# Two-layer decoder: quantized product, routed LoRA, rotary cross-attention, gated LoRA

A Trainium2 kernel in Tile, and a series of changes to it. Each change is traced through the code, then its result is given.

The kernel adds a quantized product to x, applies a routed LoRA linear layer, then cross-attention with rotary embedding and a gated LoRA layer. Most large products use seven half-size products, formed from sums on VectorE or GpSimd and recombined from PSUM banks. Attention is a generator over 71 windows of three phases; window n writes the scores of head n + 2, exponentiates head n + 1 and attends head n, while the output projection of the previous group advances a few steps. SBUF tiles come from shared tags (`u8` 14 slots, `u4` 17, `u2` 10) and PSUM tiles from `wide` (2) and `b` (4). Tile inserts the waits; under `tc.manual_schedule` the named engines keep code order, so a slot must be released by work that does not stand behind its next writer.

## The inputs

The reference program's inputs, by name, type and shape:

~~~text
x: float32 [2, 512, 1024]
ctx_4096: float32 [2, 1024, 1024]
mask_BxSxS2_ff0: float32 [2, 512, 1024]
L0_xattn_x1_scale: float32 [1]
L0_xattn_x1_zp: float32 [1]
L0_xattn_x2_scale: float32 [1]
L0_xattn_x2_zp: float32 [1]
L0_ffn_W: float32 [1024, 1024]
L0_ffn_b: float32 [1024]
L0_ffn_A: float32 [8, 16, 1024]
L0_ffn_B: float32 [8, 1024, 16]
L0_ffn_router_W: float32 [8, 1024]
L0_ffn_router_b: float32 [8]
L1_xattn_wq: float32 [1024, 4096]
L1_xattn_wk: float32 [1024, 1024]
L1_xattn_wv: float32 [1024, 1024]
L1_xattn_wo: float32 [4096, 1024]
L1_ffn_W_up: float32 [1024, 1024]
L1_ffn_gate_w: float32 [4, 1024]
L1_ffn_expert_bias: float32 [4]
L1_ffn_lora_A: float32 [4, 8, 1024]
L1_ffn_lora_B: float32 [4, 1024, 8]
~~~

## The kernel

This version passes the check below.

~~~python
from contextlib import ExitStack
from itertools import chain
import numpy as np
import concourse.bass as bass
import concourse.tile as tile
from concourse import mybir
from concourse._compat import with_exitstack
from concourse.bass import ts
from concourse.masks import make_identity
F32 = mybir.dt.float32
BF16 = mybir.dt.bfloat16
AF = mybir.ActivationFunctionType
ALU = mybir.AluOpType
AX = mybir.AxisListType
P = 128
B, S, D = 2, 512, 1024
S2 = 1024
NH, NKV, DH = 32, 8, 128
GRP = NH // NKV
E0, R0 = 8, 16
E1, R1 = 4, 8
Q_START, Q_END = 179, S - 1
LORA_SCALING = 2.0
EPS = 1e-5
QMAX = 255.0
RND = 12582912.0
QMID = 128.0
NT = S // P
NC = D // P
NKT = S2 // P
HALF = 512
ATT_SCALE = float(np.float32(1.0) / np.sqrt(np.float32(DH)))
@with_exitstack
def decoder_kernel(
    ctx: ExitStack,
    tc: tile.TileContext,
    x_in: bass.AP,
    ctx_in: bass.AP,
    ctxT_in: bass.AP,
    maskT_in: bass.AP,
    qparams: dict,
    w0T: bass.AP,
    b0: bass.AP,
    a0T: bass.AP,
    bl0T: bass.AP,
    r0T: bass.AP,
    rb0: bass.AP,
    wq: bass.AP,
    wk: bass.AP,
    wv: bass.AP,
    wo: bass.AP,
    wupT: bass.AP,
    gaT: bass.AP,
    ebias: bass.AP,
    bl1T: bass.AP,
    cos_in: bass.AP,
    sin_in: bass.AP,
    out: bass.AP,
):
    nc = tc.nc
    const = ctx.enter_context(tc.tile_pool(name="const", bufs=1))
    sb = ctx.enter_context(tc.tile_pool(name="sb", bufs=1))
    ps = ctx.enter_context(tc.tile_pool(name="ps", bufs=2, space=bass.MemoryType.PSUM))
    dr = ctx.enter_context(tc.tile_pool(name="dr", bufs=1, space=bass.MemoryType.DRAM))
    n_tiles = [0]
    def new(shape, tag, bufs, dtype=F32):
        n_tiles[0] += 1
        return sb.tile(list(shape), dtype, tag=tag, name=f"{tag}_{n_tiles[0]}", bufs=bufs)
    def u8(shape, dtype=F32):
        return new(shape, "u8", 14, dtype)
    def u4(shape, dtype=F32):
        return new(shape, "u4", 17, dtype)
    def u2(shape, dtype=F32):
        return new(shape, "u2", 10, dtype)
    def small(shape):
        return new(shape, "small", 16)
    def ps_wide():
        n_tiles[0] += 1
        return ps.tile([P, D], F32, tag="wide", name=f"wide_{n_tiles[0]}", bufs=2)
    def ps_b(shape=(P, HALF), dtype=F32):
        n_tiles[0] += 1
        return ps.tile(list(shape), dtype, tag="b", name=f"b_{n_tiles[0]}", bufs=4)
    def ps_tr():
        return ps_b((P, 4, P))
    def spill(shape, name):
        return dr.tile(list(shape), F32, tag=name, name=name, bufs=1)
    ident = const.tile([P, P], F32, name="ident")
    make_identity(nc, ident)
    eps_t = const.tile([P, 1], F32, name="eps_t")
    nc.gpsimd.memset(eps_t, EPS)
    prefer = const.tile([P, E1], F32, name="prefer")
    for e in range(E1):
        nc.gpsimd.memset(prefer[:, e : e + 1], float(E1 - e))
    sel = const.tile([P, E0], F32, name="sel")
    nc.vector.tensor_reduce(sel, ident.rearrange("p (e r) -> p e r", r=R0), AX.X, ALU.add)
    qp = {}
    for name, ap in qparams.items():
        t = const.tile([P, 1], F32, name=f"qp_{name}")
        nc.gpsimd.dma_start(t, ap.partition_broadcast(P))
        qp[name] = t
    for side in ("x1", "x2"):
        t = const.tile([P, 1], F32, name=f"qp_inv_{side}")
        nc.vector.reciprocal(t, qp[f"{side}_scale"])
        qp[f"{side}_inv"] = t
    c_x1 = const.tile([P, 1], F32, name="c_x1")
    c_x2 = const.tile([P, 1], F32, name="c_x2")
    for c_t, side in ((c_x1, "x1"), (c_x2, "x2")):
        nc.vector.tensor_scalar(c_t, qp[f"{side}_zp"], -1.0, QMID, ALU.mult, ALU.add)
    kc2 = const.tile([P, 1], F32, name="kc2")
    nc.vector.tensor_scalar_mul(kc2, c_x2, float(D))
    s12 = const.tile([P, 1], F32, name="s12")
    nc.vector.tensor_tensor(s12, qp["x1_scale"], qp["x2_scale"], ALU.mult)
    ident_b = const.tile([P, P], BF16, name="ident_b")
    nc.vector.tensor_copy(ident_b, ident)
    ones_b = const.tile([P, P], BF16, name="ones_b")
    nc.vector.memset(ones_b, 1.0)
    rb_t = const.tile([P, E0], F32, name="rb_t")
    nc.gpsimd.dma_start(rb_t, rb0.partition_broadcast(P))
    eb_t = const.tile([P, E1], F32, name="eb_t")
    nc.gpsimd.dma_start(eb_t, ebias.partition_broadcast(P))
    r0_t = const.tile([P, NC, E0], F32, name="r0_t")
    nc.gpsimd.dma_start(r0_t, r0T.rearrange("(c p) e -> p c e", p=P))
    NGA = E1 + E1 * R1
    ga_t = const.tile([P, NC, NGA], F32, name="ga_t")
    nc.gpsimd.dma_start(ga_t, gaT.rearrange("(c p) e -> p c e", p=P))
    cos_t = [const.tile([P, HALF], F32, name="cos_t"), None]
    sin_t = [const.tile([P, HALF], F32, name="sin_t"), None]
    evac = [0]
    def copy_out(dst, src):
        evac[0] += 1
        if evac[0] % 2:
            nc.scalar.copy(dst, src)
        else:
            nc.vector.tensor_copy(dst, src)
    def moments(x_t, mv):
        stats = small([P, 2, 6])
        for i in range(2):
            nc.vector.bn_stats(stats[:, i, :], x_t[:, ts(i, HALF)])
        nc.vector.bn_aggr(mv, stats)
    def scaled(x_t, mean, rstd):
        h = u4([P, D])
        nc.vector.tensor_scalar(h, x_t, mean, rstd, ALU.subtract, ALU.mult)
        return h
    def layernorm(x_t):
        mv = small([P, 2])
        moments(x_t, mv)
        rstd = small([P, 1])
        nc.scalar.activation(rstd, mv[:, 1:2], AF.Sqrt, bias=eps_t)
        nc.vector.reciprocal(rstd, rstd)
        return scaled(x_t, mv[:, 0:1], rstd)
    def all_moments(b):
        mv, ready = small([P, NT, 2]), []
        for t in range(NT):
            moments(rows(b, t), mv[:, t, :])
            yield ready
        rstd = small([P, NT])
        nc.scalar.activation(rstd, mv[:, :, 1], AF.Sqrt, bias=eps_t)
        yield ready
        nc.vector.reciprocal(rstd, rstd)
        ready += [(mv[:, t, 0:1], rstd[:, t : t + 1]) for t in range(NT)]
        yield ready
    def quantized(dst, src, side):
        nc.vector.tensor_scalar(
            src, src, qp[f"{side}_inv"], qp[f"{side}_zp"], ALU.mult, ALU.add
        )
        nc.vector.tensor_scalar(src, src, 0.0, QMAX, ALU.max, ALU.min)
        nc.vector.tensor_scalar(dst, src, RND, RND + QMID, ALU.add, ALU.subtract)
    def transposed(src, dsts):
        tr = ps_wide().rearrange("p (i n) -> p i n", n=P)
        for i in range(NC):
            nc.tensor.transpose(tr[:, i, :], src[:, ts(i, P)], ident)
        nc.scalar.copy(dsts[0], tr[:, 0:4, :])
        nc.vector.tensor_copy(dsts[1], tr[:, 4:8, :])
    def rope(dst, acc, half, scale):
        for _ in rope_steps(dst, acc, half, scale, nc.vector):
            pass
    def rope_steps(dst, acc, half, scale, eng):
        rot = u2([P, HALF])
        nc.scalar.activation(rot[0:64, :], acc[64:128, :], AF.Copy, scale=scale)
        nc.scalar.activation(rot[64:128, :], acc[0:64, :], AF.Copy, scale=scale)
        yield
        nc.vector.scalar_tensor_tensor(
            dst, acc, scale, cos_t[half], ALU.mult, ALU.mult
        )
        eng.tensor_tensor(rot, rot, sin_t[half], ALU.mult)
        eng.tensor_tensor(dst, dst, rot, ALU.add)
    def left_sums(eng, *args):
        return last_of(left_steps(eng, *args))
    def right_sums(eng, *args):
        return last_of(right_steps(eng, *args))
    def last_of(steps):
        for result in steps:
            pass
        return result
    def left_steps(eng, a11, a12, a21, a22, fresh):
        s1 = fresh()
        eng.tensor_tensor(s1, a21, a22, ALU.add)
        yield
        s2 = fresh()
        eng.tensor_tensor(s2, s1, a11, ALU.subtract)
        yield
        eng.tensor_tensor(a21, a11, a21, ALU.subtract)
        yield
        s4 = fresh()
        eng.tensor_tensor(s4, a12, s2, ALU.subtract)
        yield [a11, a12, s4, a22, s1, s2, a21]
    def right_steps(eng, b11, b12, b21, b22, fresh):
        t1 = fresh()
        eng.tensor_tensor(t1, b12, b11, ALU.subtract)
        yield
        t2 = fresh()
        eng.tensor_tensor(t2, b22, t1, ALU.subtract)
        yield
        eng.tensor_tensor(b12, b22, b12, ALU.subtract)
        yield
        t4 = fresh()
        eng.tensor_tensor(t4, b21, t2, ALU.subtract)
        yield [b11, b21, b22, t4, t1, t2, b12]
    def seven(product, emit):
        banks = {}
        for i in (1, 2, 6, 7, 5, 4, 3):
            first = {2: 1, 4: 7, 3: 5}.get(i, i)
            if i == first:
                banks[i] = ps_b()
            acc = banks[first]
            product(i, acc, i == first)
            if i == 1:
                u, c22, c21 = u2([P, HALF]), None, None
                nc.scalar.copy(u, acc)
            elif i == 2:
                emit(0, 0, acc)
            elif i == 6:
                nc.vector.tensor_tensor(u, u, acc, ALU.add)
            elif i == 7:
                c22 = u2([P, HALF])
                nc.vector.tensor_tensor(c22, u, acc, ALU.add)
            elif i == 5:
                nc.vector.tensor_tensor(c22, c22, acc, ALU.add)
                emit(1, 1, c22)
            elif i == 4:
                c21 = u2([P, HALF])
                nc.vector.tensor_tensor(c21, u, acc, ALU.add)
                emit(1, 0, c21)
            else:
                nc.vector.tensor_tensor(u, u, acc, ALU.add)
                emit(0, 1, u)
            yield
    def seven_onto(product, place, order=(1, 6, 2, 7, 5, 4, 3)):
        banks = {}
        for i in order:
            first = {2: 1, 4: 7, 3: 5}.get(i, i)
            if i == first:
                banks[i] = ps_b()
            acc = banks[first]
            product(i, acc, i == first)
            if i == 1:
                u = u2([P, HALF])
                nc.scalar.copy(u, acc)
            elif i == 6:
                nc.vector.tensor_tensor(u, u, acc, ALU.add)
            else:
                c = place(*{2: (0, 0), 7: (1, 1), 5: (1, 1), 4: (1, 0), 3: (0, 1)}[i])
                nc.vector.tensor_tensor(c, c, acc, ALU.add)
                if i != 2 and i != 7:
                    nc.gpsimd.tensor_tensor(c, c, u, ALU.add)
            yield
    def pair(a, b):
        for _ in range(2):
            next(a)
            yield
            next(b)
            yield
        yield from a
        yield from b
    def weave(main, side, every, skip=0):
        for i, _ in enumerate(main):
            if i >= skip and (i - skip) % every == 0:
                next(side, None)
    def advance(stretches, n):
        for _ in range(n):
            next(stretches)
    def accumulate(acc, pairs, start):
        for k, (lhsT, rhs) in enumerate(pairs):
            nc.tensor.matmul(
                acc,
                lhsT,
                rhs,
                start=start and k == 0,
                stop=k == len(pairs) - 1,
                skip_group_check=True,
            )
    def quad_weights(dram, q):
        raw = []
        for mh in range(2):
            for ch in range(2):
                w = u4([P, 4, 256])
                nc.sync.dma_start(w, dram[q, mh, ch])
                raw.append(w)
        return quad_sums(raw)
    def quad_sums(raw):
        return left_sums(nc.vector, *raw, lambda: u4([P, 4, 256]))
    x = [None] * B
    def rows(b, t):
        return x[b][t // 2][:, t % 2, :]
    def halves():
        return [u8([P, 2, D]) for _ in range(2)]
    kT_d = [[spill([P, S2], f"kT{b}_{g}") for g in range(NKV)] for b in range(B)]
    v_d = [[spill([P, NKT, 256], f"v{b}_{g}") for g in range(NKV // 2)] for b in range(B)]
    x_d = [[spill([P, 2, D], f"x{b}_{i}") for i in range(2)] for b in range(B)]
    q_d = [[spill([P, S], f"q{b}_{hd}") for hd in range(NH)] for b in range(B)]
    wo_d = [{i: spill([P, 2, HALF], f"wo{g}_{i}") for i in (4, 5, 6, 7)} for g in range(NKV)]
    def context_quarter(b, ch, kh, queue):
        t = u8([P, 4, HALF])
        queue.dma_start(
            t,
            ctxT_in[b, ts(ch, 4 * P), ts(kh, HALF)].rearrange("(c p) n -> p c n", p=P),
        )
        return t
    def context_sums(quarters):
        return right_sums(nc.vector, *quarters, lambda: u8([P, 4, HALF]))
    def quantized_product(b):
        x[b] = halves()
        for t in range(NT):
            nc.sync.dma_start(rows(b, t), x_in[b, ts(t, P), :])
        q2 = [u8([P, 4, D], BF16) for _ in range(2)]
        for k in range(NKT):
            c_t = u4([P, D])
            nc.sync.dma_start(c_t, ctx_in[b, ts(k, P), :])
            quantized(q2[k // 4][:, k % 4, :], c_t, "x2")
            if k % 2:
                yield
        x1T = u8([P, NC, S], BF16)
        rsum, l1s = [], []
        def turned(t):
            tr = ps_wide().bitcast(BF16)[:, 0 : NC * P].rearrange("p (c n) -> p c n", c=NC)
            for c in range(NC):
                nc.tensor.transpose(tr[:, c, :], l1s[t][:, ts(c, P)], ident_b)
            copy_out(x1T[:, :, ts(t, P)], tr)
        for t in range(NT):
            h = layernorm(rows(b, t))
            l1 = u2([P, D], BF16)
            quantized(l1, h, "x1")
            r = small([P, 1])
            nc.scalar.activation(h, l1, AF.Copy, accum_out=r)
            nc.vector.tensor_scalar(r, r, c_x2, None, ALU.mult)
            rsum.append(r)
            l1s.append(l1)
            if t > 1:
                turned(t - 2)
            yield
        turned(NT - 2)
        yield
        turned(NT - 1)
        cs = ps_wide()
        for n in range(2):
            for k in range(NKT):
                nc.tensor.matmul(
                    cs[:, ts(n, HALF)],
                    ones_b,
                    q2[k // 4][:, k % 4, ts(n, HALF)],
                    start=(k == 0),
                    stop=(k == NKT - 1),
                )
        csum = u4([P, D])
        nc.vector.tensor_scalar(csum, cs, kc2, c_x1, ALU.add, ALU.mult)
        yield
        for t in range(NT):
            acc = ps_wide()
            for n in range(2):
                for c in range(NC):
                    nc.tensor.matmul(
                        acc[:, ts(n, HALF)],
                        x1T[:, c, ts(t, P)],
                        q2[c // 4][:, c % 4, ts(n, HALF)],
                        start=(c == 0),
                        stop=(c == NC - 1),
                    )
            y = u4([P, D])
            nc.vector.scalar_tensor_tensor(y, acc, rsum[t], csum, ALU.add, ALU.add)
            xs = rows(b, t)
            nc.vector.scalar_tensor_tensor(xs, y, s12, xs, ALU.mult, ALU.add)
            yield
    def keys(b, q, ctx_ops, w):
        def group(m):
            def product(i, acc, start):
                accumulate(
                    acc,
                    [(w[i - 1][:, c, ts(m, P)], ctx_ops[i - 1][:, c, :]) for c in range(4)],
                    start,
                )
            def emit(i, j, src):
                dst = u2([P, HALF]) if (i, j) == (0, 0) else src
                rope(dst, src, j, 1.0)
                nc.sync.dma_start(kT_d[b][4 * q + 2 * i + m][:, ts(j, HALF)], dst)
            return seven(product, emit)
        return group(0), group(1)
    def values(b, q, ctx_ops, w):
        def blocks(kp):
            def product(i, acc, start):
                for n in range(2):
                    accumulate(
                        acc[:, ts(n, 256)],
                        [
                            (ctx_ops[i - 1][:, c, ts(2 * kp + n, P)], w[i - 1][:, c, :])
                            for c in range(4)
                        ],
                        start and n == 0,
                    )
            def emit(i, j, src):
                if (i, j) == (0, 0):
                    dst = u2([P, HALF])
                    nc.scalar.copy(dst, src)
                    src = dst
                nc.sync.dma_start(
                    v_d[b][2 * q + i][:, 4 * j + 2 * kp : 4 * j + 2 * kp + 2, :],
                    src.rearrange("p (k n) -> p k n", k=2),
                )
            return seven(product, emit)
        return blocks(0), blocks(1)
    def transposed_norm(b, places, ready=None):
        h = None
        for t in range(NT + 1):
            ahead = None
            if t < NT:
                ahead = scaled(rows(b, t), *ready[t]) if ready else layernorm(rows(b, t))
            if t:
                transposed(h, [places[j][t - 1] for j in range(2)])
            h = ahead
            yield
    def normed(b, tile, n, ready=None):
        if n == 2:
            hs = [tile([P, 4, S]) for _ in range(2)]
            quarters = [[hs[ch][:, :, ts(th, 256)] for ch in range(2)] for th in range(2)]
        else:
            quarters = [[tile([P, 4, 256]) for _ in range(2)] for _ in range(2)]
        steps = transposed_norm(
            b,
            [[quarters[t // 2][j][:, :, ts(t % 2, P)] for t in range(NT)] for j in range(2)],
            ready,
        )
        return quarters, steps
    def token_sums(quarters, fresh):
        return left_sums(
            nc.vector, quarters[0][0], quarters[0][1], quarters[1][0], quarters[1][1], fresh
        )
    def chunk(quarters, c, t):
        return quarters[t // 2][c // 4][:, c % 4, ts(t % 2, P)]
    def matrix(dram, tile, n):
        parts = []
        for i in range(4 // n):
            quarters = []
            for ch in range(2):
                for nh in range(2):
                    t = tile([P, n, HALF])
                    nc.sync.dma_start(
                        t,
                        dram[4 * P * ch + n * P * i : 4 * P * ch + n * P * (i + 1), ts(nh, HALF)].rearrange(
                            "(c p) n -> p c n", p=P
                        ),
                    )
                    quarters.append(t)
            parts.append(right_sums(nc.vector, *quarters, lambda: tile([P, n, HALF])))
        return lambda i, c: parts[c // n][i - 1][:, c % n, :]
    def linear(b, h_ops, w_ops, tT, bl):
        def blocks(s):
            lora = {2: (0, 0), 4: (1, 0), 5: (1, 1), 3: (2, 1)}
            def product(i, acc, start):
                pairs = [
                    (h_ops[i - 1][:, c, ts(s, P)], w_ops(i, c))
                    for c in range(4)
                ]
                if i in lora:
                    th, nh = lora[i]
                    pairs.append((tT()[th][:, ts(s, P)], bl[:, ts(nh, HALF)]))
                accumulate(acc, pairs, start)
            return seven_onto(
                product,
                lambda i, j: rows(b, 2 * i + s)[:, ts(j, HALF)],
                (1, 2, 6, 7, 5, 4, 3),
            )
        return pair(blocks(0), blocks(1))
    def split_tokens(tT, diff):
        nc.vector.tensor_tensor(diff, tT[:, 0:256], tT[:, 256:S], ALU.subtract)
        return tT[:, 0:256], tT[:, 256:S], diff
    def routed(b, quarters, a_t, b_t, result):
        for t in range(NT):
            nc.gpsimd.tensor_tensor(rows(b, t), rows(b, t), b_t, ALU.add)
        qm = small([P, 2, NC])
        for j in range(2):
            cs = slice(4 * j, 4 * j + 4)
            nc.vector.tensor_reduce(
                qm[:, 0, cs], quarters[0][j][:, :, Q_START:], AX.X, ALU.add
            )
            nc.vector.tensor_reduce(
                qm[:, 1, cs], quarters[1][j][:, :, : Q_END - 256], AX.X, ALU.add
            )
        nc.vector.tensor_tensor(qm[:, 0, :], qm[:, 0, :], qm[:, 1, :], ALU.add)
        nc.vector.tensor_scalar_mul(qm[:, 0, :], qm[:, 0, :], 1.0 / (Q_END - Q_START))
        yield
        yield
        racc = ps_b()
        for c in range(NC):
            nc.tensor.matmul(
                racc[:, :E0],
                qm[:, 0, c : c + 1].to_broadcast([P, P]),
                r0_t[:, c, :],
                start=(c == 0),
                stop=(c == NC - 1),
            )
        lg = small([P, E0])
        nc.vector.tensor_tensor(lg, racc[:, :E0], rb_t, ALU.add)
        nmx = small([P, 1])
        nc.vector.tensor_reduce(nmx, lg, AX.X, ALU.max, negate=True)
        ssum = small([P, 1])
        nc.scalar.activation(lg, lg, AF.Exp, bias=nmx, accum_out=ssum)
        nc.vector.reciprocal(ssum, ssum)
        nc.vector.tensor_tensor(lg, lg, sel, ALU.mult)
        rt = small([P, 1])
        nc.vector.tensor_reduce(rt, lg, AX.X, ALU.add)
        nc.vector.tensor_scalar(rt, rt, ssum, LORA_SCALING, ALU.mult, ALU.mult)
        yield
        yield
        yield
        tacc = ps_b()
        for th in range(2):
            for c in range(NC):
                nc.tensor.matmul(
                    tacc[:, ts(th, 256)],
                    a_t[:, c, :],
                    quarters[th][c // 4][:, c % 4, :],
                    start=(c == 0),
                    stop=(c == NC - 1),
                )
        tT, diff = u2([P, S]), u2([P, 256])
        nc.vector.tensor_scalar(tT, tacc, rt, None, ALU.mult)
        result[b] = split_tokens(tT, diff)
        yield
    def queries(q, h_ops, w, later=None):
        def head(m):
            def product(i, acc, start):
                accumulate(
                    acc,
                    [(w[i - 1][:, c, ts(m, P)], h_ops[i - 1][:, c, :]) for c in range(4)],
                    start,
                )
            def finish(i, j, src):
                dst = u2([P, HALF]) if (i, j) == (0, 0) else src
                eng = nc.vector if later is None else nc.gpsimd
                yield from rope_steps(dst, src, 0, ATT_SCALE, eng)
                nc.sync.dma_start(q_d[j][4 * q + 2 * i + m], dst)
            def emit(i, j, src):
                steps = finish(i, j, src)
                next(steps)
                if later is None:
                    next(steps, None)
                else:
                    later.append(steps)
            return seven(product, emit)
        return head(0), head(1)
    def output_sums(g):
        raw = []
        for kh in range(2):
            t = u8([P, 2, 2, HALF])
            nc.sync.dma_start(
                t,
                wo[ts(2 * g + kh, 2 * P), :].rearrange("(i p) (j n) -> p j i n", p=P, j=2),
            )
            raw.append(t)
        sums = u8([P, 2, 2, HALF])
        places = iter([sums[:, 0], sums[:, 1], raw[1][:, 0]])
        ops = right_sums(
            nc.vector, raw[0][:, 0], raw[0][:, 1], raw[1][:, 0], raw[1][:, 1], lambda: next(places)
        )
        for i in (4, 5, 6, 7):
            nc.sync.dma_start(wo_d[g][i], ops[i - 1])
    def output_operand(g, i):
        t = u4([P, 2, HALF])
        if i < 4:
            kh, nh = {1: (0, 0), 2: (1, 0), 3: (1, 1)}[i]
            nc.sync.dma_start(
                t,
                wo[ts(2 * g + kh, 2 * P), ts(nh, HALF)].rearrange("(i p) n -> p i n", p=P),
            )
        else:
            nc.sync.dma_start(t, wo_d[g][i])
        return t
    def over_partitions(src, op, negate=False):
        src = src.rearrange("p (q t) -> p t q", t=NT)
        tr = ps_wide()[:, 0:HALF].rearrange("p (t q) -> p t q", t=NT)
        for t in range(NT):
            nc.tensor.transpose(tr[:, t, :], src[:, t, :], ident)
        r = small([P, NT])
        nc.vector.tensor_reduce(r, tr, AX.X, op, negate=negate)
        return r
    def to_row(col):
        n_tiles[0] += 1
        row = dr.tile([S], F32, tag="row", name=f"row_{n_tiles[0]}", bufs=8)
        nc.scalar.dma_start(row.rearrange("(p t) -> p t", t=NT), col)
        return row
    def from_row(row):
        t = u2([P, S])
        nc.scalar.dma_start(t, row.partition_broadcast(P))
        return t
    mask = [None] * 4
    class Head:
        def __init__(self, n, kv, oT):
            self.b, self.hd = n // NH, n % NH
            self.kT, self.v = kv
            self.oT = oT
            self.qT = u2([P, S])
            nc.sync.dma_start(self.qT, q_d[self.b][self.hd])
            self.e = []
        def scores(self, j):
            if j % 2 == 0:
                self.e.append(u8([P, 4, S]))
            sc = ps_wide()
            for n in range(2):
                nc.tensor.matmul(
                    sc[:, ts(n, HALF)],
                    self.kT[:, ts(2 * j + n, P)],
                    self.qT,
                    start=True,
                    stop=True,
                )
            if self.hd == 0:
                mask[j] = u4([P, 2, S])
                nc.sync.dma_start(
                    mask[j],
                    maskT_in[self.b, ts(j, 2 * P), :].rearrange("(k p) q -> p k q", p=P),
                )
            js = slice(2 * (j % 2), 2 * (j % 2) + 2)
            nc.vector.tensor_tensor(
                self.e[j // 2][:, js, :], sc.rearrange("p (k q) -> p k q", k=2), mask[j], ALU.add
            )
        def tree(self):
            e = self.e
            m = self.m = u4([P, 2, S])
            nc.vector.tensor_tensor(m, e[0][:, 0:2, :], e[0][:, 2:4, :], ALU.max)
            yield
            nc.vector.tensor_tensor(m, m, e[1][:, 0:2, :], ALU.max)
            yield
            nc.vector.tensor_tensor(m, m, e[1][:, 2:4, :], ALU.max)
            yield
            nc.vector.tensor_tensor(m[:, 0, :], m[:, 0, :], m[:, 1, :], ALU.max)
            yield
        def turn_maximum(self):
            self.nmx = over_partitions(self.m[:, 0, :], ALU.max, True)
            self.nmx = to_row(self.nmx)
        def turn_sum(self):
            den = over_partitions(self.d[:, 0, :], ALU.add)
            nc.vector.reciprocal(den, den)
            self.den = to_row(den)
        def place_maximum(self):
            self.nmf = ps_b()
            nc.scalar.copy(self.nmf, self.nmx)
        def exponential(self, j):
            e = self.e[j]
            nc.vector.tensor_tensor(
                e, e, self.nmf.unsqueeze(1).to_broadcast([P, 4, S]), ALU.add
            )
            nc.scalar.activation(e, e, AF.Exp)
            if j == 0:
                d = self.d = u4([P, 2, S])
                nc.gpsimd.tensor_tensor(d, e[:, 0:2, :], e[:, 2:4, :], ALU.add)
            else:
                d = self.d
                nc.gpsimd.tensor_tensor(d, d, e[:, 0:2, :], ALU.add)
                nc.gpsimd.tensor_tensor(d, d, e[:, 2:4, :], ALU.add)
                nc.gpsimd.tensor_tensor(d[:, 0, :], d[:, 0, :], d[:, 1, :], ALU.add)
        def attend(self, j):
            if j == 0:
                self.acc = ps_b()
            for k in range(4 * j, 4 * j + 4):
                nc.tensor.matmul(
                    self.acc,
                    self.v[:, k, :],
                    self.e[j][:, k % 4, :],
                    start=(k == 0),
                    stop=(k == NKT - 1),
                )
            if j:
                nc.scalar.copy(self.oT, self.acc)
        def normalize(self):
            nc.gpsimd.tensor_tensor(self.oT, self.oT, self.den, ALU.mult)
    def projection(b, o_ops, w_ops):
        for s in range(2):
            def product(i, acc, start):
                accumulate(
                    acc,
                    [(o_ops[i - 1][:, h, ts(s, P)], w_ops[i][:, h, :]) for h in range(2)],
                    start,
                )
            yield from seven_onto(product, lambda i, j: rows(b, 2 * i + s)[:, ts(j, HALF)])
    def attention(extra):
        total = B * NH
        heads, outs, kv = {}, {}, {}
        stretches = iter(())
        def rotate():
            for rotation in extra["later"]:
                next(rotation, None)
            extra["later"].clear()
        def begin(n):
            if n >= total:
                return
            gg = n // GRP
            if gg not in kv:
                b, g = gg // NKV, gg % NKV
                kT = u4([P, S2])
                nc.sync.dma_start(kT, kT_d[b][g])
                v = u4([P, NKT, DH])
                nc.sync.dma_start(v, v_d[b][g // 2][:, :, ts(g % 2, DH)])
                kv[gg] = kT, v
                outs[gg] = u8([P, GRP, S])
            heads[n] = Head(n, kv[gg], outs[gg][:, n % GRP, :])
        begin(0)
        for n in range(-2, total + GRP + 1):
            new, mid, old = heads.get(n + 2), heads.get(n + 1), heads.get(n)
            begin(n + 3)
            if new:
                for j in range(4):
                    new.scores(j)
            yield
            if n - 1 in heads:
                heads.pop(n - 1).normalize()
            if n == GRP - 1 or n == NH:
                x[n // NH] = halves()
                for t, d in zip(x[n // NH], x_d[n // NH]):
                    nc.sync.dma_start(t, d)
            if GRP <= n <= total and n % GRP == 0:
                oT = outs.pop(n // GRP - 1)
                sums = u8([P, 3, 2, 256])
                places = iter(range(3))
                o_ops = left_sums(
                    nc.gpsimd,
                    oT[:, 0:2, 0:256],
                    oT[:, 2:4, 0:256],
                    oT[:, 0:2, 256:S],
                    oT[:, 2:4, 256:S],
                    lambda: sums[:, next(places)],
                )
                following = n // GRP - 1, o_ops
            tree = new.tree() if new else iter(())
            k = (n - 1) % GRP
            if n > GRP and k == 0:
                gg, o_ops = following
                stretches = projection(gg // NKV, o_ops, dict(w_ops))
            for _ in range(3 + k % 2 if n > GRP else 0):
                next(stretches, None)
                next(tree, None)
            if n > GRP and gg + 1 < B * NKV:
                for i in {2: (1, 6, 2), 3: (7, 5, 4, 3)}.get(k, ()):
                    w_ops[i] = output_operand((gg + 1) % NKV, i)
            for _ in range(extra.pop(n, 0)):
                for _ in range(2):
                    next(tree, None)
                next(extra["products"])
            if n == GRP:
                w_ops = {i: output_operand(0, i) for i in (1, 6, 2, 7, 5, 4, 3)}
            for _ in tree:
                pass
            rotate()
            yield
            if mid:
                mid.place_maximum()
            if old:
                old.turn_sum()
                old.attend(0)
            elif new:
                new.turn_maximum()
            if mid:
                mid.exponential(0)
            if old:
                old.den = from_row(old.den)
                if new:
                    new.turn_maximum()
            if mid:
                mid.exponential(1)
            if new:
                new.nmx = from_row(new.nmx)
            if old:
                old.attend(1)
            yield
    def gated(quarters):
        zT, diff = u2([P, S]), u2([P, 256])
        gaccs = ps_wide().rearrange("p (t n) -> p t n", t=NT)
        for t in range(NT):
            for c in range(NC):
                nc.tensor.matmul(
                    gaccs[:, t, :NGA],
                    chunk(quarters, c, t),
                    ga_t[:, c, :],
                    start=(c == 0),
                    stop=(c == NC - 1),
                )
            yield
        zs = []
        for t in range(NT):
            gacc = gaccs[:, t, :]
            lg = small([P, E1])
            nc.vector.tensor_tensor(lg, gacc[:, :E1], eb_t, ALU.add)
            mx = small([P, 1])
            nc.vector.tensor_reduce(mx, lg, AX.X, ALU.max)
            nc.vector.tensor_scalar(lg, lg, mx, None, ALU.is_equal)
            nc.vector.tensor_tensor(lg, lg, prefer, ALU.mult)
            nc.vector.tensor_reduce(mx, lg, AX.X, ALU.max)
            nc.vector.tensor_scalar(lg, lg, mx, None, ALU.is_equal)
            if t % 2 == 0:
                z2 = u2([P, 2, P])
                nc.gpsimd.memset(z2, 0.0)
            z = z2[:, t % 2]
            nc.vector.tensor_tensor(
                z[:, : E1 * R1].rearrange("p (e r) -> p e r", r=R1),
                gacc[:, E1:NGA].rearrange("p (e r) -> p e r", r=R1),
                lg.unsqueeze(2).to_broadcast([P, E1, R1]),
                ALU.mult,
            )
            zs.append(z)
        yield
        tr = ps_tr()
        for t, z in enumerate(zs):
            nc.tensor.transpose(tr[:, t, :], z, ident)
        nc.vector.tensor_copy(zT, tr.rearrange("p t n -> p (t n)"))
        yield split_tokens(zT, diff)
    ctx.enter_context(tc.manual_schedule(engines={mybir.EngineType.PE}))
    wk_raw = [[u4([P, 4, 256]) for _ in range(4)] for _ in range(2)]
    ctx_raw = [u8([P, 4, HALF]) for _ in range(4)]
    def load_weight(q, mh, ch):
        nc.sync.dma_start(wk_raw[q][2 * mh + ch], wk[q, mh, ch])
    def load_context(queue, ch, kh, cs):
        queue.dma_start(
            ctx_raw[2 * ch + kh][:, cs, :],
            ctxT_in[0, ts(ch, 4 * P), ts(kh, HALF)].rearrange("(c p) n -> p c n", p=P)[:, cs, :],
        )
    for c in range(4):
        cs = slice(c, c + 1)
        nc.sync.dma_start(wk_raw[0][0][:, cs, :], wk[0, 0, 0][:, cs, :])
        load_context(nc.scalar, 0, 0, cs)
    load_weight(0, 0, 1)
    load_context(nc.scalar, 1, 0, slice(0, 2))
    load_context(nc.sync, 1, 0, slice(2, 4))
    load_weight(1, 0, 0)
    load_weight(1, 0, 1)
    nc.sync.dma_start(cos_t[0], cos_in[:, 0:HALF])
    nc.sync.dma_start(sin_t[0], sin_in[:, 0:HALF])
    for ch in range(2):
        load_weight(0, 1, ch)
        load_context(nc.sync, ch, 1, slice(0, 4))
    late = u4([P, 2, HALF])
    nc.sync.dma_start(late[:, 0, :], cos_in[:, HALF:S2])
    nc.sync.dma_start(late[:, 1, :], sin_in[:, HALF:S2])
    cos_t[1], sin_t[1] = late[:, 0, :], late[:, 1, :]
    for ch in range(2):
        load_weight(1, 1, ch)
    ctx_ops = [ctx_raw[0], ctx_raw[2]] + [None] * 5
    w = [wk_raw[q][0:2] + [None] * 5 for q in range(2)]
    first = [keys(0, q, ctx_ops, w[q]) for q in range(2)]
    with tc.manual_schedule(engines={mybir.EngineType.DVE}):
        rights = right_steps(nc.vector, *ctx_raw, lambda: u8([P, 4, HALF]))
        lefts = left_steps(nc.vector, *wk_raw[0], lambda: u4([P, 4, 256]))
        advance(rights, 2)
        advance(lefts, 2)
        for g in first[0]:
            next(g)
        next(first[0][0])
        next(rights)
        next(lefts)
        next(first[0][1])
        w[0][:] = next(lefts)
        ctx_ops[:] = next(rights)
        for _ in range(2):
            for g in first[1]:
                next(g)
    w[1][:] = quad_sums(wk_raw[1])
    side = chain(quantized_product(0), quantized_product(1))
    for b in range(B):
        if b == 1:
            ctx_raw = [context_quarter(1, ch, kh, nc.scalar) for ch in range(2) for kh in range(2)]
            w = quad_weights(wk, 0)
            ctx_ops = context_sums(ctx_raw)
        for i, stage in enumerate((keys, keys, values, values)):
            if b == 0 and i < 2:
                main = chain(*first[i])
            else:
                main = pair(*stage(b, i % 2, ctx_ops, w))
            weave(main, side, 2, 8 if b == 0 and i == 0 else 0)
            if i < 3 and (b, i) != (0, 0):
                w = quad_weights((wk, wv)[(i + 1) // 2], (i + 1) % 2)
            if i == 1 and b == 1:
                for _ in side:
                    pass
                ab_t = u8([P, 2, D])
                a_t, b_t = ab_t[:, 0].rearrange("p (c m) -> p c m", c=NC), ab_t[:, 1]
                nc.sync.dma_start(a_t, a0T.rearrange("(c p) m -> p c m", p=P))
                nc.gpsimd.dma_start(b_t, b0.partition_broadcast(P))
                tT = [None] * B
                hs, steps = normed(0, u8, 2)
                side = chain(steps, routed(0, hs, a_t, b_t, tT))
    for _ in side:
        pass
    def eights():
        places = (t[:, 2 * i : 2 * i + 2, :] for t in (u8([P, 4, S]), u8([P, 4, S])) for i in range(2))
        return lambda: next(places).rearrange("p c (i n) -> p (c i) n", i=2)
    hb = [[], []]
    def query_norm(b):
        hb[b] = [u8([P, 4, S]) for _ in range(2)]
        return transposed_norm(
            b, [[hb[b][j][:, :, ts(t, P)] for t in range(NT)] for j in range(2)]
        )
    bl_t = u8([P, D])
    nc.sync.dma_start(bl_t, bl0T)
    w_ops = matrix(w0T, u4, 2)
    for b in range(B):
        main = linear(b, token_sums(hs, eights()), w_ops, lambda: tT[b], bl_t)
        if b == 0:
            hs, steps = normed(1, u8, 2)
            side = chain(steps, routed(1, hs, a_t, b_t, tT))
        else:
            side = query_norm(0)
        weave(main, side, 1 + b, 3)
        for _ in side:
            pass
    def put_away(b):
        for t, d in zip(x[b], x_d[b]):
            nc.sync.dma_start(d, t)
    put_away(0)
    w = [quad_weights(wq, 0), quad_weights(wq, 1)]
    side = query_norm(1)
    h_ops = [hb[0][0], hb[0][1]] + [None] * 5
    early = [head for q in range(2) for head in queries(q, h_ops, w[q])]
    for _ in range(2):
        for head in early:
            next(head)
            next(side, None)
    put_away(1)
    h_ops[:] = right_sums(
        nc.vector, hb[0][0], hb[1][0], hb[0][1], hb[1][1], lambda: u8([P, 4, HALF])
    )
    later = []
    for q in range(NH // 4):
        heads = (
            early[2 * q : 2 * q + 2]
            if q < 2
            else queries(q, h_ops, w, later if q == NH // 4 - 1 else None)
        )
        main = chain(*heads) if q < 2 else pair(*heads)
        for g in ((0,), (1,), (2,), (3,), (4,), (5,), (6, 7), ())[q]:
            output_sums(g)
        if q < NH // 4 - 1:
            for _ in main:
                pass
            if q > 0:
                w = quad_weights(wq, q + 1)
    extra = {-2: 3, -1: 3, 0: 2, 1: 2, 2: 2, 3: 1, 4: 1}
    steps = attention({**extra, "products": main, "later": later})
    stats = all_moments(0)
    last = {"zT": [None] * B, "w": [None] * 7, "h": [None] * 7}
    def turn_away():
        last["ready"] = next(stats)
        put_away(0)
        hs = [u8([P, 4, S]) for _ in range(2)]
        last["hs"] = [[hs[ch][:, :, ts(th, 256)] for ch in range(2)] for th in range(2)]
    def fetch_half(i):
        last["rows"] = u8([P, 2, D])
        nc.sync.dma_start(last["rows"], x_d[0][i])
    def scale_row(t):
        mean, rstd = last["ready"][t]
        r = last["rows"][:, t % 2, :]
        nc.vector.tensor_scalar(r, r, mean, rstd, ALU.subtract, ALU.mult)
    def turn_row(t):
        transposed(
            last["rows"][:, t % 2, :],
            [last["hs"][t // 2][j][:, :, ts(t % 2, P)] for j in range(2)],
        )
    def fetch_weight(i, ch, nh):
        t = last["w"][i - 1] = u8([P, 4, HALF])
        nc.sync.dma_start(
            t,
            wupT[ts(ch, 4 * P), ts(nh, HALF)].rearrange("(c p) n -> p c n", p=P),
        )
    def fetch_rows():
        x[0] = halves()
        for t, d in zip(x[0], x_d[0]):
            nc.sync.dma_start(t, d)
    def begin_map():
        hs = last["hs"]
        last["h"][:2] = hs[0]
        last["gates"] = gated(hs)
    hooks = {(42, 0): [lambda: next(stats)], (42, 1): [turn_away]}
    for t in range(NT):
        hooks[(38 + t, 1)] = [lambda: next(stats)]
    for i in range(2):
        n = 44 + 4 * i
        hooks[(n, 2)] = [lambda i=i: fetch_half(i)]
        hooks[(n + 1, 1)] = [lambda i=i: scale_row(2 * i)]
        hooks[(n + 2, 1)] = [lambda i=i: turn_row(2 * i), lambda i=i: scale_row(2 * i + 1)]
        hooks[(n + 3, 1)] = [lambda i=i: turn_row(2 * i + 1)]
    hooks[(61, 2)] = [
        lambda: fetch_weight(1, 0, 0),
        lambda: fetch_weight(2, 1, 0),
        fetch_rows,
        begin_map,
    ]
    hooks[(62, 1)] = [lambda: advance(last["gates"], 4)]
    hooks[(62, 2)] = [
        lambda: next(last["gates"]),
        lambda: fetch_weight(7, 0, 1),
        lambda: fetch_weight(3, 1, 1),
    ]
    with tc.manual_schedule(
        engines={
            mybir.EngineType.DVE,
            mybir.EngineType.Activation,
            mybir.EngineType.Pool,
        }
    ):
        for i in range(3 * (B * NH + 2)):
            next(steps)
            n, phase = divmod(i, 3)
            for act in hooks.get((n - 2, phase), ()):
                act()
            if (n - 2, phase) == (63, 1):
                zTs = [next(last["gates"]), None]
                h_ops, parts = last["h"], last["w"]
                w_ops = lambda i, c: parts[i - 1][:, c, :]
                bl_t = u4([P, D])
                nc.sync.dma_start(bl_t, bl1T)
                main = linear(0, h_ops, w_ops, lambda: zTs[0], bl_t)
                advance(main, 2)
    h_ops[:] = token_sums(last["hs"], lambda: u4([P, 4, 256]))
    for _ in range(2):
        next(steps)
    parts[:] = right_sums(
        nc.vector, parts[0], parts[6], parts[1], parts[2], lambda: u8([P, 4, HALF])
    )
    advance(main, 5)
    for _ in steps:
        pass
    hs, norms = normed(1, u4, 4)
    gates = gated(hs)
    def turned_and_gated():
        next(norms)
        yield
        next(norms)
        yield
        for _ in range(3):
            next(norms)
            next(gates)
            yield
        next(gates)
        yield
        next(gates)
        yield
    side = turned_and_gated()
    weave(main, side, 1)
    for _ in side:
        pass
    for t in range(NT):
        nc.sync.dma_start(out[0, ts(t, P), :], rows(0, t))
    main = linear(1, token_sums(hs, lambda: u4([P, 4, 256])), w_ops, lambda: zTs[1], bl_t)
    advance(main, 2)
    zTs[1] = next(gates)
    for _ in main:
        pass
    for t in range(NT):
        nc.sync.dma_start(out[1, ts(t, P), :], rows(1, t))
def rope_tables():
    inv = (1.0 / np.float32(10000.0) ** (np.arange(0, DH, 2, dtype=np.float32) / DH)).astype(
        np.float32
    )
    ang = np.arange(S2, dtype=np.float32)[None, :] * inv[:, None]
    cos, sin = np.cos(ang), np.sin(ang)
    return (
        np.ascontiguousarray(np.concatenate([cos, cos]), np.float32),
        np.ascontiguousarray(np.concatenate([-sin, sin]), np.float32),
    )
def kernel(**inputs):
    import concourse.bacc as bacc
    from concourse.bass_utils import run_bass_kernel_spmd
    a = {k: np.asarray(v) for k, v in inputs.items()}
    cos, sin = rope_tables()
    lora1 = np.zeros((P, D), np.float32)
    lora1[: E1 * R1] = a["L1_ffn_lora_B"].transpose(0, 2, 1).reshape(E1 * R1, D)
    def by_quad(w):
        n = w.shape[1] // HALF
        return w.reshape(2, 4, P, n, 2, HALF // 2).transpose(3, 4, 0, 2, 1, 5)
    given = {
        "x_in": a["x"],
        "ctx_in": a["ctx_4096"],
        "ctxT_in": a["ctx_4096"].transpose(0, 2, 1),
        "maskT_in": a["mask_BxSxS2_ff0"].transpose(0, 2, 1),
        "x1_scale": a["L0_xattn_x1_scale"],
        "x1_zp": a["L0_xattn_x1_zp"],
        "x2_scale": a["L0_xattn_x2_scale"],
        "x2_zp": a["L0_xattn_x2_zp"],
        "w0T": a["L0_ffn_W"].T,
        "b0": a["L0_ffn_b"],
        "a0T": a["L0_ffn_A"].reshape(E0 * R0, D).T,
        "bl0T": a["L0_ffn_B"].transpose(0, 2, 1).reshape(E0 * R0, D),
        "r0T": a["L0_ffn_router_W"].T,
        "rb0": a["L0_ffn_router_b"],
        "wq": by_quad(a["L1_xattn_wq"]),
        "wk": by_quad(a["L1_xattn_wk"]),
        "wv": by_quad(a["L1_xattn_wv"]),
        "wo": a["L1_xattn_wo"],
        "wupT": a["L1_ffn_W_up"].T,
        "gaT": np.concatenate(
            [a["L1_ffn_gate_w"].T, a["L1_ffn_lora_A"].reshape(E1 * R1, D).T], axis=1
        ),
        "ebias": a["L1_ffn_expert_bias"],
        "bl1T": lora1,
        "cos_in": cos,
        "sin_in": sin,
    }
    nc = bacc.Bacc("TRN2", target_bir_lowering=False, num_devices=1)
    arrays, aps = {}, {}
    for name, arr in given.items():
        arr = np.ascontiguousarray(arr)
        arrays[f"in_{name}_dram"] = arr
        aps[name] = nc.dram_tensor(
            f"in_{name}_dram", arr.shape, mybir.dt.from_np(arr.dtype), kind="ExternalInput"
        ).ap()
    qparams = {k: aps.pop(k) for k in ("x1_scale", "x1_zp", "x2_scale", "x2_zp")}
    y = nc.dram_tensor("out_0_dram", (B, S, D), F32, kind="ExternalOutput").ap()
    with tile.TileContext(nc) as tc:
        decoder_kernel(tc, qparams=qparams, out=y, **aps)
    r = run_bass_kernel_spmd(nc, [arrays], core_ids=[0])
    return r.results[0]["out_0_dram"]
~~~

## The check

Each version is built for the chip and then run in the instruction-level simulator with its race detector on. The run must end, and the outputs must be finite and agree with the reference within bounds. A version can fail by a data race (a PSUM bank conflict among them), a semaphore race, a deadlock, NaN or inf, wrong values, a read of memory that it has not written, or a refusal by the build. The simulator fills memory that was never written with NaN and refuses most reads of bytes that still belong to an earlier tile. Tile gives a tile its slot at its first write; tiles of one tag take their slots in the order in which the code first writes them, while other ready work may be reordered; a deadlock over slots is found when the kernel is built.

## Change 1, to the kernel above

~~~diff
--- before.py
+++ after.py
@@ -172,9 +172,9 @@
         nc.scalar.copy(dsts[0], tr[:, 0:4, :])
         nc.vector.tensor_copy(dsts[1], tr[:, 4:8, :])
     def rope(dst, acc, half, scale):
-        for _ in rope_steps(dst, acc, half, scale, nc.vector):
+        for _ in rope_steps(dst, acc, half, scale):
             pass
-    def rope_steps(dst, acc, half, scale, eng):
+    def rope_steps(dst, acc, half, scale):
         rot = u2([P, HALF])
         nc.scalar.activation(rot[0:64, :], acc[64:128, :], AF.Copy, scale=scale)
         nc.scalar.activation(rot[64:128, :], acc[0:64, :], AF.Copy, scale=scale)
@@ -182,8 +182,8 @@
         nc.vector.scalar_tensor_tensor(
             dst, acc, scale, cos_t[half], ALU.mult, ALU.mult
         )
-        eng.tensor_tensor(rot, rot, sin_t[half], ALU.mult)
-        eng.tensor_tensor(dst, dst, rot, ALU.add)
+        nc.vector.tensor_tensor(rot, rot, sin_t[half], ALU.mult)
+        nc.vector.tensor_tensor(dst, dst, rot, ALU.add)
     def left_sums(eng, *args):
         return last_of(left_steps(eng, *args))
     def right_sums(eng, *args):
@@ -545,8 +545,7 @@
                 )
             def finish(i, j, src):
                 dst = u2([P, HALF]) if (i, j) == (0, 0) else src
-                eng = nc.vector if later is None else nc.gpsimd
-                yield from rope_steps(dst, src, 0, ATT_SCALE, eng)
+                yield from rope_steps(dst, src, 0, ATT_SCALE)
                 nc.sync.dma_start(q_d[j][4 * q + 2 * i + m], dst)
             def emit(i, j, src):
                 steps = finish(i, j, src)
@@ -758,12 +757,12 @@
                 w_ops = {i: output_operand(0, i) for i in (1, 6, 2, 7, 5, 4, 3)}
             for _ in tree:
                 pass
-            rotate()
             yield
             if mid:
                 mid.place_maximum()
             if old:
                 old.turn_sum()
+                rotate()
                 old.attend(0)
             elif new:
                 new.turn_maximum()
@@ -779,6 +778,7 @@
                 new.nmx = from_row(new.nmx)
             if old:
                 old.attend(1)
+            rotate()
             yield
     def gated(quarters):
         zT, diff = u2([P, S]), u2([P, 256])
@@ -950,7 +950,7 @@
                 pass
             if q > 0:
                 w = quad_weights(wq, q + 1)
-    extra = {-2: 3, -1: 3, 0: 2, 1: 2, 2: 2, 3: 1, 4: 1}
+    extra = {-2: 3, -1: 2, 0: 2, 1: 2, 2: 2, 3: 2, 4: 1}
     steps = attention({**extra, "products": main, "later": later})
     stats = all_moments(0)
     last = {"zT": [None] * B, "w": [None] * 7, "h": [None] * 7}
@@ -994,12 +994,8 @@
         hooks[(n + 1, 1)] = [lambda i=i: scale_row(2 * i)]
         hooks[(n + 2, 1)] = [lambda i=i: turn_row(2 * i), lambda i=i: scale_row(2 * i + 1)]
         hooks[(n + 3, 1)] = [lambda i=i: turn_row(2 * i + 1)]
-    hooks[(61, 2)] = [
-        lambda: fetch_weight(1, 0, 0),
-        lambda: fetch_weight(2, 1, 0),
-        fetch_rows,
-        begin_map,
-    ]
+    hooks[(60, 2)] = [lambda: fetch_weight(1, 0, 0), lambda: fetch_weight(2, 1, 0)]
+    hooks[(61, 2)] = [fetch_rows, begin_map]
     hooks[(62, 1)] = [lambda: advance(last["gates"], 4)]
     hooks[(62, 2)] = [
         lambda: next(last["gates"]),
~~~

The change runs every rope on VectorE, moves `rotate()` later in each window, respreads the `extra` product steps, and fetches two `wupT` quarters at `(60, 2)`. Two things are to be checked: whether the fourteen `u8` slots hold those quarters together with head 63's `e` tiles when its scores are written, and whether the deferred ropes release their `u2` slots and `b` banks before earlier-queued work needs them.

Hooks run after their phase, so both `fetch_weight` tiles are first written before window 61's scores, and tiles of one tag keep code order. By then `u8` holds `x[1]` (2), `last["hs"]` (2), group 14's output and `sums` (2), group 15's output (1), `e` of heads 61 and 62 (4) and the quarters (2): 13. Head 63's first `e` tile is the fourteenth; its second, at `j` = 2, finds no slot.

That mask addition stops VectorE, which keeps code order. The products for `j` = 2 and 3 then fill both `wide` slots unread. TensorE goes on in code order to `old.turn_sum()`, whose transposes need a `wide` slot, with `old.attend(0)` behind them. Only head 61's attends could free `u8` slots now. The addition waits for the attend, the attend for the transposes, the transposes for the addition.

The ropes end in window 4: `b` peaks at four banks, `u2` at seven tiles, and a `rotate()` in each window empties `later`. They hold nothing at window 61, where the build deadlocks.

Verdict: it deadlocks.

Result: the version deadlocked.

~~~text
DeadlockException: Deadlock detected!
Tile u8_2280_9761 (needed by I-9765, InstTensorTensor from kernel.py::631) is waiting for a slot of tag 'u8' of pool 'sb' (bufs=14); all of that tag's slots are held by u8_1561_7055, u8_1562_7056, u8_1817_8014, u8_1818_8015, u8_2083_9028, u8_2180_9390, u8_2225_9562, u8_2228_9571, u8_2250_9650, u8_2253_9659, u8_2256_9669, u8_2275_9748, u8_2276_9750, u8_2277_9752.
Tile wide_2288_9790 (needed by I-9791, InstMatmult from kernel.py::590) is waiting for a slot of tag 'wide' of pool 'ps' (bufs=2); all of that tag's slots are held by wide_2281_9762, wide_2282_9766.
If the tiles on a line above must be live at the same time, raise bufs= for their tag or give some of them another tag.
  line 1120, in kernel: with tile.TileContext(nc) as tc:
~~~

## Change 2, to the kernel above

~~~diff
--- before.py
+++ after.py
@@ -758,15 +758,16 @@
                 w_ops = {i: output_operand(0, i) for i in (1, 6, 2, 7, 5, 4, 3)}
             for _ in tree:
                 pass
-            rotate()
             yield
             if mid:
                 mid.place_maximum()
             if old:
                 old.turn_sum()
-                old.attend(0)
             elif new:
                 new.turn_maximum()
+            rotate()
+            if old:
+                old.attend(0)
             if mid:
                 mid.exponential(0)
             if old:
~~~

The change moves `rotate()` from the end of the tree phase to the next phase, after `turn_sum` or `turn_maximum` and before `attend(0)`. Two things are to be checked: whether `place_maximum` can get a `b` bank while accumulators of ropes in `later` are still unread, and whether the ten `u2` slots suffice, in first-write order, with each `rot` held longer.

Of the four emits per head only `emit(0, 0, acc)` gives a rope a PSUM source; the others pass `c22`, `c21` or `u`, whose bank VectorE has already read. Under `pair` the two such emits fall in windows -2 and -1. In window -2 `mid` is `None`, so no `nmf` is placed. In window -1 the second head's bank is unread, product 7 keeps one for product 4, product 6's has been added, and `nmf` makes three of four. The fullest is window 2: products 7 and 5, `nmf` and `self.acc`, four, none of them held for `rotate()`.

For `u2` the fullest point is window 0 before `rotate()`: one `qT`, one `nmx`, two `u`, `c22`, `c21` and two `rot`, eight of ten. `place_maximum` then releases `nmx` and `rotate()` four more, before `from_row` writes `den` and the next `nmx`. Windows -2 and -1 reach five and six, `dst` included.

ScalarE and VectorE read the accumulators; GpSimd's part touches only SBUF, and the Trainium skill's PSUM page bars GpSimd from PSUM. Every slot is released by earlier code.

Verdict: it passes the check.

Result: the version passed the check.

## Change 3, to the kernel above

~~~diff
--- before.py
+++ after.py
@@ -172,9 +172,9 @@
         nc.scalar.copy(dsts[0], tr[:, 0:4, :])
         nc.vector.tensor_copy(dsts[1], tr[:, 4:8, :])
     def rope(dst, acc, half, scale):
-        for _ in rope_steps(dst, acc, half, scale, nc.vector):
+        for _ in rope_steps(dst, acc, half, scale):
             pass
-    def rope_steps(dst, acc, half, scale, eng):
+    def rope_steps(dst, acc, half, scale):
         rot = u2([P, HALF])
         nc.scalar.activation(rot[0:64, :], acc[64:128, :], AF.Copy, scale=scale)
         nc.scalar.activation(rot[64:128, :], acc[0:64, :], AF.Copy, scale=scale)
@@ -182,8 +182,8 @@
         nc.vector.scalar_tensor_tensor(
             dst, acc, scale, cos_t[half], ALU.mult, ALU.mult
         )
-        eng.tensor_tensor(rot, rot, sin_t[half], ALU.mult)
-        eng.tensor_tensor(dst, dst, rot, ALU.add)
+        nc.vector.tensor_tensor(rot, rot, sin_t[half], ALU.mult)
+        nc.vector.tensor_tensor(dst, dst, rot, ALU.add)
     def left_sums(eng, *args):
         return last_of(left_steps(eng, *args))
     def right_sums(eng, *args):
@@ -545,8 +545,7 @@
                 )
             def finish(i, j, src):
                 dst = u2([P, HALF]) if (i, j) == (0, 0) else src
-                eng = nc.vector if later is None else nc.gpsimd
-                yield from rope_steps(dst, src, 0, ATT_SCALE, eng)
+                yield from rope_steps(dst, src, 0, ATT_SCALE)
                 nc.sync.dma_start(q_d[j][4 * q + 2 * i + m], dst)
             def emit(i, j, src):
                 steps = finish(i, j, src)
@@ -758,12 +757,12 @@
                 w_ops = {i: output_operand(0, i) for i in (1, 6, 2, 7, 5, 4, 3)}
             for _ in tree:
                 pass
-            rotate()
             yield
             if mid:
                 mid.place_maximum()
             if old:
                 old.turn_sum()
+                rotate()
                 old.attend(0)
             elif new:
                 new.turn_maximum()
@@ -779,6 +778,7 @@
                 new.nmx = from_row(new.nmx)
             if old:
                 old.attend(1)
+            rotate()
             yield
     def gated(quarters):
         zT, diff = u2([P, S]), u2([P, 256])
@@ -950,7 +950,7 @@
                 pass
             if q > 0:
                 w = quad_weights(wq, q + 1)
-    extra = {-2: 3, -1: 3, 0: 2, 1: 2, 2: 2, 3: 1, 4: 1}
+    extra = {-2: 3, -1: 2, 0: 2, 1: 2, 2: 2, 3: 2, 4: 1}
     steps = attention({**extra, "products": main, "later": later})
     stats = all_moments(0)
     last = {"zT": [None] * B, "w": [None] * 7, "h": [None] * 7}
@@ -959,18 +959,15 @@
         put_away(0)
         hs = [u8([P, 4, S]) for _ in range(2)]
         last["hs"] = [[hs[ch][:, :, ts(th, 256)] for ch in range(2)] for th in range(2)]
-    def fetch_half(i):
-        last["rows"] = u8([P, 2, D])
-        nc.sync.dma_start(last["rows"], x_d[0][i])
+    def fetch_row(t):
+        r = last["row"] = u4([P, D])
+        nc.sync.dma_start(r, x_d[0][t // 2][:, t % 2, :])
     def scale_row(t):
         mean, rstd = last["ready"][t]
-        r = last["rows"][:, t % 2, :]
+        r = last["row"]
         nc.vector.tensor_scalar(r, r, mean, rstd, ALU.subtract, ALU.mult)
     def turn_row(t):
-        transposed(
-            last["rows"][:, t % 2, :],
-            [last["hs"][t // 2][j][:, :, ts(t % 2, P)] for j in range(2)],
-        )
+        transposed(last["row"], [last["hs"][t // 2][j][:, :, ts(t % 2, P)] for j in range(2)])
     def fetch_weight(i, ch, nh):
         t = last["w"][i - 1] = u8([P, 4, HALF])
         nc.sync.dma_start(
@@ -988,18 +985,12 @@
     hooks = {(42, 0): [lambda: next(stats)], (42, 1): [turn_away]}
     for t in range(NT):
         hooks[(38 + t, 1)] = [lambda: next(stats)]
-    for i in range(2):
-        n = 44 + 4 * i
-        hooks[(n, 2)] = [lambda i=i: fetch_half(i)]
-        hooks[(n + 1, 1)] = [lambda i=i: scale_row(2 * i)]
-        hooks[(n + 2, 1)] = [lambda i=i: turn_row(2 * i), lambda i=i: scale_row(2 * i + 1)]
-        hooks[(n + 3, 1)] = [lambda i=i: turn_row(2 * i + 1)]
-    hooks[(61, 2)] = [
-        lambda: fetch_weight(1, 0, 0),
-        lambda: fetch_weight(2, 1, 0),
-        fetch_rows,
-        begin_map,
-    ]
+        hooks[(43 + 3 * t, 2)] = [lambda t=t: fetch_row(t)]
+        hooks[(45 + 3 * t, 1)] = [lambda t=t: scale_row(t)]
+        hooks[(46 + 3 * t, 1)] = [lambda t=t: turn_row(t)]
+    hooks[(59, 2)] = [lambda: fetch_weight(1, 0, 0)]
+    hooks[(60, 2)] = [lambda: fetch_weight(2, 1, 0)]
+    hooks[(61, 2)] = [fetch_rows, begin_map]
     hooks[(62, 1)] = [lambda: advance(last["gates"], 4)]
     hooks[(62, 2)] = [
         lambda: next(last["gates"]),
~~~

The change puts all ropes on VectorE, delays `rotate()`, respreads `extra`, fetches normalization rows singly into `u4`, and fetches two `wupT` quarters at `(59, 2)` and `(60, 2)`. Two things are to be checked: whether `u4` has a slot for each `last["row"]` beside the attention tiles, and whether the fourteen `u8` slots hold the quarters beside the `sums`, `outs` and `e` tiles written next.

In `u4` attention keeps four `mask`, seven `w_ops`, `d`, `m` and three of `kT` and `v`: 16. When the next pair loads, the old `kT` is a fourth, but `m` is not yet written. `turn_row(t)` at `(46 + 3 * t, 1)` precedes `fetch_row(t + 1)` at `(46 + 3 * t, 2)`, so one row lives at a time: 17 of 17.

In window 60 `u8` holds `x[1]` (2), `last["hs"]` (2), group 13's output and `sums` (2), group 14's output, six `e` tiles and one quarter: 14. Group 14's `sums` waits only for group 13's last products, which release two. Group 15's output follows, head 60's `e` tiles go, and the second quarter makes 13. Head 63's first `e` takes the last slot; its second has none.

VectorE stops at that `j` = 2 addition, so both `wide` slots stay unread. `old.turn_sum()` needs one, and on TensorE it stands before head 61's attends, the next work that releases `u8`. Addition, attend and transposes wait in a circle.

Verdict: it deadlocks.

Result: the version deadlocked.

~~~text
DeadlockException: Deadlock detected!
Tile u8_2282_9765 (needed by I-9769, InstTensorTensor from kernel.py::631) is waiting for a slot of tag 'u8' of pool 'sb' (bufs=14); all of that tag's slots are held by u8_1561_7055, u8_1562_7056, u8_1817_8014, u8_1818_8015, u8_2084_9020, u8_2182_9394, u8_2227_9566, u8_2230_9575, u8_2251_9652, u8_2253_9656, u8_2256_9665, u8_2259_9675, u8_2278_9754, u8_2279_9756.
Tile wide_2290_9794 (needed by I-9795, InstMatmult from kernel.py::590) is waiting for a slot of tag 'wide' of pool 'ps' (bufs=2); all of that tag's slots are held by wide_2283_9766, wide_2284_9770.
If the tiles on a line above must be live at the same time, raise bufs= for their tag or give some of them another tag.
  line 1115, in kernel: with tile.TileContext(nc) as tc:
~~~

## Change 4, to the kernel above

~~~diff
--- before.py
+++ after.py
@@ -172,9 +172,9 @@
         nc.scalar.copy(dsts[0], tr[:, 0:4, :])
         nc.vector.tensor_copy(dsts[1], tr[:, 4:8, :])
     def rope(dst, acc, half, scale):
-        for _ in rope_steps(dst, acc, half, scale, nc.vector):
+        for _ in rope_steps(dst, acc, half, scale):
             pass
-    def rope_steps(dst, acc, half, scale, eng):
+    def rope_steps(dst, acc, half, scale):
         rot = u2([P, HALF])
         nc.scalar.activation(rot[0:64, :], acc[64:128, :], AF.Copy, scale=scale)
         nc.scalar.activation(rot[64:128, :], acc[0:64, :], AF.Copy, scale=scale)
@@ -182,8 +182,8 @@
         nc.vector.scalar_tensor_tensor(
             dst, acc, scale, cos_t[half], ALU.mult, ALU.mult
         )
-        eng.tensor_tensor(rot, rot, sin_t[half], ALU.mult)
-        eng.tensor_tensor(dst, dst, rot, ALU.add)
+        nc.vector.tensor_tensor(rot, rot, sin_t[half], ALU.mult)
+        nc.vector.tensor_tensor(dst, dst, rot, ALU.add)
     def left_sums(eng, *args):
         return last_of(left_steps(eng, *args))
     def right_sums(eng, *args):
@@ -545,8 +545,7 @@
                 )
             def finish(i, j, src):
                 dst = u2([P, HALF]) if (i, j) == (0, 0) else src
-                eng = nc.vector if later is None else nc.gpsimd
-                yield from rope_steps(dst, src, 0, ATT_SCALE, eng)
+                yield from rope_steps(dst, src, 0, ATT_SCALE)
                 nc.sync.dma_start(q_d[j][4 * q + 2 * i + m], dst)
             def emit(i, j, src):
                 steps = finish(i, j, src)
@@ -758,12 +757,12 @@
                 w_ops = {i: output_operand(0, i) for i in (1, 6, 2, 7, 5, 4, 3)}
             for _ in tree:
                 pass
-            rotate()
             yield
             if mid:
                 mid.place_maximum()
             if old:
                 old.turn_sum()
+                rotate()
                 old.attend(0)
             elif new:
                 new.turn_maximum()
@@ -779,6 +778,7 @@
                 new.nmx = from_row(new.nmx)
             if old:
                 old.attend(1)
+            rotate()
             yield
     def gated(quarters):
         zT, diff = u2([P, S]), u2([P, 256])
@@ -950,7 +950,7 @@
                 pass
             if q > 0:
                 w = quad_weights(wq, q + 1)
-    extra = {-2: 3, -1: 3, 0: 2, 1: 2, 2: 2, 3: 1, 4: 1}
+    extra = {-2: 3, -1: 2, 0: 2, 1: 2, 2: 2, 3: 2, 4: 1}
     steps = attention({**extra, "products": main, "later": later})
     stats = all_moments(0)
     last = {"zT": [None] * B, "w": [None] * 7, "h": [None] * 7}
~~~

The change runs every rope on VectorE, calls `rotate()` after `turn_sum` and again at each window's end, and moves one product step in `extra` from window -1 to window 3. Two things are to be checked: whether the four `b` banks cover pending product accumulators beside `nmf` and `self.acc`, and whether the ten `u2` slots cover the deferred `rot` and `dst` tiles in first-write order.

The product steps now run 3, 2, 2, 2, 2, 2, 1 over windows -2 to 4, fourteen as `pair` yields. Only `emit(0, 0, acc)` leaves a PSUM bank unread for a rope. In window -1 that is the second head's bank; product 6's has been added, `nmf` is placed, and no `attend` exists yet, so the closing `rotate()` reads the bank with two held. In window 0 products 7 and 5 keep banks for products 4 and 3, beside `nmf` and `self.acc`: exactly four. Window 1 finishes both on VectorE; windows 2 and 3 hold three.

In `u2`, windows -2 and -1 reach six when the closing `rotate()` writes `dst`. Window 1 holds `qT`, `nmx`, two `u`, `c21` and two `rot`: seven. Window 3 holds `qT`, `nmx`, `u`, `c22`, `c21` and two `rot`: seven. From window 0 the first `rotate()` releases the deferred `rot` and `dst` tiles before `from_row` writes `den` and `nmx`.

Ten slots exceed seven, and each release comes from earlier code, so the engines in code order never wait on themselves.

Verdict: it passes the check.

Result: the version passed the check.

## Change 5, on top of change 4

~~~diff
--- before.py
+++ after.py
@@ -959,18 +959,15 @@
         put_away(0)
         hs = [u8([P, 4, S]) for _ in range(2)]
         last["hs"] = [[hs[ch][:, :, ts(th, 256)] for ch in range(2)] for th in range(2)]
-    def fetch_half(i):
-        last["rows"] = u8([P, 2, D])
-        nc.sync.dma_start(last["rows"], x_d[0][i])
+    def fetch_row(t):
+        r = last["row"] = u4([P, D])
+        nc.sync.dma_start(r, x_d[0][t // 2][:, t % 2, :])
     def scale_row(t):
         mean, rstd = last["ready"][t]
-        r = last["rows"][:, t % 2, :]
+        r = last["row"]
         nc.vector.tensor_scalar(r, r, mean, rstd, ALU.subtract, ALU.mult)
     def turn_row(t):
-        transposed(
-            last["rows"][:, t % 2, :],
-            [last["hs"][t // 2][j][:, :, ts(t % 2, P)] for j in range(2)],
-        )
+        transposed(last["row"], [last["hs"][t // 2][j][:, :, ts(t % 2, P)] for j in range(2)])
     def fetch_weight(i, ch, nh):
         t = last["w"][i - 1] = u8([P, 4, HALF])
         nc.sync.dma_start(
@@ -988,18 +985,11 @@
     hooks = {(42, 0): [lambda: next(stats)], (42, 1): [turn_away]}
     for t in range(NT):
         hooks[(38 + t, 1)] = [lambda: next(stats)]
-    for i in range(2):
-        n = 44 + 4 * i
-        hooks[(n, 2)] = [lambda i=i: fetch_half(i)]
-        hooks[(n + 1, 1)] = [lambda i=i: scale_row(2 * i)]
-        hooks[(n + 2, 1)] = [lambda i=i: turn_row(2 * i), lambda i=i: scale_row(2 * i + 1)]
-        hooks[(n + 3, 1)] = [lambda i=i: turn_row(2 * i + 1)]
-    hooks[(61, 2)] = [
-        lambda: fetch_weight(1, 0, 0),
-        lambda: fetch_weight(2, 1, 0),
-        fetch_rows,
-        begin_map,
-    ]
+        hooks[(43 + 3 * t, 2)] = [lambda t=t: fetch_row(t)]
+        hooks[(45 + 3 * t, 1)] = [lambda t=t: scale_row(t)]
+        hooks[(46 + 3 * t, 1)] = [lambda t=t: turn_row(t)]
+    hooks[(60, 2)] = [lambda: fetch_weight(1, 0, 0), lambda: fetch_weight(2, 1, 0)]
+    hooks[(61, 2)] = [fetch_rows, begin_map]
     hooks[(62, 1)] = [lambda: advance(last["gates"], 4)]
     hooks[(62, 2)] = [
         lambda: next(last["gates"]),
~~~

The change fetches, scales and transposes the normalization rows one at a time through `u4` tiles instead of `u8` halves, and moves two `wupT` quarter fetches to `(60, 2)`. Two things are to be checked: whether the fourteen `u8` slots hold both quarters beside head 63's `e` tiles before `attend` frees any, and whether the seventeen `u4` slots hold each `last["row"]` from `fetch_row` through `turn_row`.

The hook `(60, 2)` runs after head 60's attends, and its two `fetch_weight` tiles come before window 61's scores in code order. `u8` then holds `x[1]` (2), `last["hs"]` (2), group 14's output and `sums` (2), group 15's output (1), `e` of heads 61 and 62 (4) and two quarters: 13. Head 63's first `e` makes 14, and its second, written at `j` = 2, would be the fifteenth.

VectorE, in code order, stops at that mask addition. The `j` = 2 and 3 products stay unread in the two `wide` slots. TensorE reaches the transposes of `old.turn_sum()`, which need a third, and head 61's `attend` calls stand behind them. Those attends alone could release `u8` slots here: head 62's come a window later, and the quarters wait for `linear`. The circle is addition, attend, transposes, addition.

The `u4` rows do fit: four `mask`, seven `w_ops`, three of `kT` and `v`, `d`, `m` and one row make 17, since `turn_row(t)` precedes `fetch_row(t + 1)`. The `u8` circle alone stops the build.

Verdict: it deadlocks.

Result: the version deadlocked.

~~~text
DeadlockException: Deadlock detected!
Tile u8_2282_9765 (needed by I-9769, InstTensorTensor from kernel.py::631) is waiting for a slot of tag 'u8' of pool 'sb' (bufs=14); all of that tag's slots are held by u8_1561_7055, u8_1562_7056, u8_1817_8014, u8_1818_8015, u8_2084_9020, u8_2182_9394, u8_2227_9566, u8_2230_9575, u8_2252_9654, u8_2255_9663, u8_2258_9673, u8_2277_9752, u8_2278_9754, u8_2279_9756.
Tile wide_2290_9794 (needed by I-9795, InstMatmult from kernel.py::590) is waiting for a slot of tag 'wide' of pool 'ps' (bufs=2); all of that tag's slots are held by wide_2283_9766, wide_2284_9770.
If the tiles on a line above must be live at the same time, raise bufs= for their tag or give some of them another tag.
  line 1114, in kernel: with tile.TileContext(nc) as tc:
~~~
